# A change to a kernel

A Trainium2 kernel in raw Bass. Each change is traced through the code before it is run; then its result is given, and at the end why.

## The inputs

From the reference program:

~~~python
kernel_name = 'mk_vit_tower_d1_tok_img256_r4_248e32'
~~~

The reference program's inputs, by name, type and shape:

~~~text
x: float32 [32, 64, 64, 64]
L0_tok_ln_q_w: float32 [64]
L0_tok_ln_q_b: float32 [64]
L0_tok_Wq: float32 [64, 64]
L0_tok_ln_kv_w: float32 [64]
L0_tok_ln_kv_b: float32 [64]
L0_tok_Wkv: float32 [128, 64]
L0_tok_proj_w: float32 [64, 64]
L0_tok_proj_b: float32 [64]
L0_attn_Wx: float32 [64, 128]
L0_attn_bx: float32 [128]
L0_attn_Wbc: float32 [64, 256]
L0_attn_bbc: float32 [256]
L0_attn_Wd: float32 [64, 128]
L0_attn_bd: float32 [128]
L0_attn_Wy: float32 [128, 64]
L0_attn_by: float32 [64]
L0_ffn_w1s: float32 [255, 64]
L0_ffn_b1s: float32 [255]
L0_ffn_w2s: float32 [255, 64, 64]
L0_ffn_b2s: float32 [255, 64]
~~~

## The kernel

This version passes the check below. Parts that the changes do not touch are left out, as marked.

~~~python
import numpy as np
import concourse.bass as bass
from concourse import mybir
from contextlib import ExitStack
F32 = mybir.dt.float32
F32R = mybir.dt.float32r
ALU = mybir.AluOpType
ACT = mybir.ActivationFunctionType
AX = mybir.AxisListType
P = 128
B, C, HW = 32, 64, 64
S = 4
TH = HW // S
TOK = TH * TH
NP = S * S
HEADS = 8
HD = C // HEADS
PIX = HW * HW
TILES = B // 2
CH = 512
# ... lines 21 to 27 stand in the diff
        return ctx.enter_context(nc.psum_tensor(name, [P, CH], F32))
# ... lines 29 to 36 stand in the diff
    va = sb("va", [P, NCH, CH])
    half_px = sb("half_px", [P, TH, 2, HW])
# ... lines 39 to 43 left out
    msq = sb("msq", [P, CH])
    rkv = sb("rkv", [P, CH])
# ... lines 46 to 60 left out
    sel = sb("sel", [P, 2, 32])
    msel = sb("msel", [P, 2, 32])
# ... lines 63 to 70 stand in the diff
    LOADS, CENTRED, MASKS = 16 * 6, 8, 32
    with ExitStack() as wctx:
        wsem = lambda n: wctx.enter_context(nc.semaphore(n))
        zeroed, loaded, masks, scaled, prod, folded = (wsem(n) for n in
            ("w_zeroed", "w_loaded", "w_masks", "w_scaled", "w_prod", "w_folded"))
        with nc.Block(no_gpsimd_drain=True) as block:
            @block.sync
            def _(sp):
                for b in range(2):
                    sp.dma_start(vec[C * b:C * b + C, 0:5], A["tok_vectors"]).then_inc(loaded, 16)
                sp.dma_start(x[:, 0, :], x_v[0, :, :]).then_inc(x_in[0], 16)
                sp.wait_ge(zeroed, 2)
                for b in range(2):
# ... lines 84 to 86 left out
                    sp.dma_start(w_ld[s, :, s], w).then_inc(loaded, 16)
                    sp.dma_start(w_out[o, s], w[:, 3, :]).then_inc(loaded, 16)
# ... lines 89 to 92 left out
            def _(pool):
                g = nc.gpsimd
                n = [0]
                def step(ins):
                    ins.then_inc(masks, 1)
                    n[0] += 1
                    pool.wait_ge(masks, n[0])
                def band(view, fill_outside, lo_base, lo_pat, lo_mul, hi_base, hi_pat, hi_mul):
                    step(g.affine_select(out=view, in_=view, compare_op=ALU.is_ge, fill=fill_outside, base=lo_base,
                                         pattern=lo_pat, channel_multiplier=lo_mul))
                    step(g.affine_select(out=view, in_=view, compare_op=ALU.is_ge, fill=fill_outside, base=hi_base,
                                         pattern=hi_pat, channel_multiplier=hi_mul))
# ... lines 105 to 109 left out
                step(g.affine_select(out=cen[:, :], in_=cen[:, :], compare_op=ALU.not_equal, fill=1.0, base=0,
                                     pattern=[[-1, P]], channel_multiplier=1))
# ... lines 112 to 148 left out
            def _(pe):
# ... lines 150 to 154 left out
                nc.tensor.matmul(b_k[1][:, 1:2], w_ld[:, 2, :], vec[:, 3:4], start=True, stop=True).then_inc(prod, 1)
                pe.wait_ge(folded, 6)
                nc.tensor.matmul(b_v[0][:, 0:1], w_ld[:, 3, :], vec[:, 6:7], start=True, stop=True).then_inc(prod, 1)
    names = (
        "px_halved px_quartered pooled pooled_squared pooled_biased q_moments q_mean_sq q_var q_ln q_rstd q_product "
        "q_scaled q_ready squared moments square_sums kv_mean_sq kv_var kv_clamped kv_ln kv_rstd kv_product v_copied "
        "qk_ready scores scores_scaled scores_max scores_shifted exps exp_sum exp_recip exps_scaled weights "
        "a_spread va_ready halved quartered paired folded attn_out h1_ready")
    done = {n: sem(n) for n in names.split()}
    block = ctx.enter_context(nc.Block(no_gpsimd_drain=True))
    def live(t):
        return 0 <= t < TILES
# ... lines 167 to 172 stand in the diff
            sp.wait_ge(done["kv_product"], NCH * (t - NX + 1))
            sp.wait_ge(done["moments"], t - NX + 1)
# ... lines 175 to 180 stand in the diff
        def square(t, part):
            if not live(t):
                return
            if part == 0:
                act.wait_ge(x_in[t % NX], 16 * (t // NX + 1))
                if t > 0:
                    act.wait_ge(done["square_sums"], t)
            a.activation(x_sq[:, 2 * part:2 * part + 2, :], x[:, t % NX, 1024 * part:1024 * part + 1024].rearrange("p (j n) -> p j n", n=CH),
                         ACT.Square).then_inc(done["squared"], 1)
        def pool_square(t):
# ... lines 191 to 195 left out
            a.activation(rs2[:, TOK:2 * TOK], rs2[:, 0:TOK], ACT.Square, scale=NP ** -0.5).then_inc(done["pooled_squared"], 1)
# ... lines 197 to 262 left out
        for t in range(TILES + 2):
# ... lines 264 to 281 left out
            square(t, 1)
            copy_v(t - 1, 5)
# ... lines 284 to 289 stand in the diff
        H2 = TH // 2
        def halve(t, h):
            if not live(t):
                return
            pool.wait_ge(x_in[t % NX], 16 * (t // NX + 1))
            v = x[:, t % NX, :].rearrange("p (h s w) -> p h s w", s=S, w=HW)
            s = slice(H2 * h, H2 * h + H2)
            if t > 0:
                pool.wait_ge(done["px_quartered"], 2 * (t - 1) + h + 1)
            g.tensor_tensor(half_px[:, s, :, :], v[:, s, 0:2, :], v[:, s, 2:4, :], ALU.add).then_inc(done["px_halved"], 1)
        def quarter(t, h):
# ... lines 301 to 303 left out
            pool.wait_ge(done["px_halved"], 2 * t + h + 1)
            if t > 0:
                pool.wait_ge(done["pooled"], t)
            g.tensor_tensor(quarter_px[:, s, :], half_px[:, s, 0, :], half_px[:, s, 1, :], ALU.add).then_inc(done["px_quartered"], 1)
# ... lines 308 to 316 left out
        def fold_row(t, e):
# ... lines 318 to 324 left out
            g.tensor_tensor(dst, p1[:, :, :, 0, :], p1[:, :, :, 1, :], ALU.add).then_inc(done["quartered"], 1)
        def fold_pairs(t):
# ... lines 327 to 332 left out
            g.tensor_tensor(pre3[:, :, :], p2[:, :, 0:2], p2[:, :, 2:4], ALU.add).then_inc(done["paired"], 1)
        def fold_last(t):
            if not live(t):
                return
            pool.wait_ge(done["paired"], t + 1)
# ... lines 338 to 344 stand in the diff
            quarter(t, 0)
            halve(t, 1)
# ... lines 347 to 351 left out
    @block.vector
    def _(v):
        d = nc.vector
        def slot(n):
# ... lines 356 to 431 left out
        def weigh(t):
# ... lines 433 to 438 left out
            for h in range(2):
                d.tensor_tensor(hs(a_sb, h), hs(b_s, h), hb(rc, h), ALU.mult).then_inc(done["weights"], 1)
        def q_var(t):
# ... lines 442 to 444 left out
            d.scalar_tensor_tensor(rq[:, :], rq[:, :], -1.0, b_x[:, TOK:2 * TOK], ALU.mult, ALU.add).then_inc(done["q_var"], 1)
        def q_scale(t):
# ... lines 447 to 452 left out
            d.tensor_tensor(qs[:, :], b_x[:, 0:TOK], rq[:, :], ALU.mult).then_inc(done["q_scaled"], 1)
        def finish(t):
            if not live(t):
                return
            v.wait_ge(done["attn_out"], t + 1)
# ... lines 458 to 472 stand in the diff
            va_mul(t - 3, 4)
# ... lines 474 to 479 stand in the diff
            scale_exps(t - 2)
            va_mul(t - 3, 6)
# ... lines 482 to 485 left out
            va_mul(t - 3, 7)
# ... lines 487 to 492 stand in the diff
        def kv(t, n):
# ... lines 494 to 496 left out
            if n == 0:
                pe.wait_ge(x_in[t % NX], 16 * (t // NX + 1))
            m = NCH * t + n
            if m > 1:
                pe.wait_ge(done["qk_ready"], m - 1)
                pe.wait_ge(done["v_copied"], m - 1)
# ... lines 503 to 505 left out
            mm(b_k[i][HI, :], w_kv[HI, 0, HI], px(t, j, HI), start=True, stop=True).then_inc(done["kv_product"], 1)
# ... lines 507 to 547 left out
        def q_moments(t):
# ... lines 549 to 553 left out
            mm(b_x[:, :], avg_px[:, :], rs2[:, :], start=True, stop=True).then_inc(done["q_moments"], 1)
        def q_mm(t):
# ... lines 556 to 558 left out
            mm(b_x[:, 0:TOK], gq[:, :], rs2[:, 0:TOK], start=True, stop=True).then_inc(done["q_product"], 1)
        def out_mm(t):
# ... lines 561 to 563 left out
            if t + 3 < TILES:
                pe.wait_ge(done["kv_mean_sq"], t + 4)
            else:
# ... lines 567 to 584 stand in the diff
            spread(t - 2, 1)
            kv(t, 0)
            scores(t - 1, 1)
            q_mm(t)
# ... lines 589 to 600 stand in the diff
BLK = 128
TOKENS = B * TOK
NBLK = (TOKENS + GRP * (BLK - 1)) // BLK
NBLK += -NBLK % 8
X0, P0, H0, ID0 = 0, 64, 76, 140
KT = 7
# ... lines 607 to 635 stand in the diff
    right, left = (sb(n, [P, QC]) for n in ("right", "left"))
    grp = sb("grp", [P, QC])
    group_no, region = sb("group_no", [P, GRP]), sb("region", [P, GRP])
    hot = sb("hot", [P, QC + 1, GRP], BF16)
    tri, one = sb("tri", [P, P], BF16), sb("one", [P, P], BF16)
    base = sb("base", [P, 2, GRP])
    rank, slot, slot_i = sb("rank", [P, QC, GRP]), sb("slot", [P, QC]), sb("slot_i", [P, 2, QC], I32)
    fill = sb("fill", [P, ROW])
    iop, ones = sb("iop", [P, 1]), sb("ones", [P, GRP])
    count, blocks, block_end, ended, steps_on = (sb(n, [P, GRP]) for n in ("count", "blocks", "block_end", "ended", "steps_on"))
    blocks_i, lead, lead_on = sb("blocks_i", [P, GRP], I32), sb("lead", [P, GRP + 1]), sb("lead_on", [P, GRP])
    block_group, block_row, block_lead = (sb(n, [P, 1]) for n in ("block_group", "block_row", "block_lead"))
# ... lines 648 to 683 stand in the diff
            sp.dma_start(dst, src).then_inc(table, 16)
            n += 16
        sp.wait_ge(consts, CONST_ALL)
        spare = rows_d[SPARE * BLK:SPARE * BLK + BLK, :]
        sp.dma_start(spare, fill[:, :]).then_inc(filled, 16)
        w2 = A["w2T"]
# ... lines 690 to 714 left out
        sp.wait_ge(filled, 16)
        heads = rows_d[0:SPARE * BLK, :].rearrange("(g r) c -> g (r c)", g=GRP)
        pads = spare[0:BLK - 1, :].rearrange("(o r) c -> o (r c)", o=1)
        sp.dma_start(heads[:, 0:(BLK - 1) * ROW], pads.broadcast_to([GRP, (BLK - 1) * ROW])).then_inc(filled, 16)
        sp.wait_ge(filled, 32)
        table_loads[0] = n
    @block.gpsimd
    def _(pool):
        g = nc.gpsimd
        n = [0]
        def step(ins):
            ins.then_inc(consts, 1)
            n[0] += 1
# ... lines 728 to 736 stand in the diff
        step(g.iota(base[:, 0, :], pattern=[[REG * BLK, GRP]], base=BLK - 1, channel_multiplier=0, allow_small_or_imprecise_dtypes=True))
        step(g.memset(tri[:, :], 1.0))
        step(g.affine_select(out=tri[:, :], in_=tri[:, :], compare_op=ALU.is_ge, fill=0.0, base=-1, pattern=[[1, P]], channel_multiplier=-1))
        step(g.memset(one[:, :], 1.0))
        step(g.memset(ones[:, :], 1.0))
        step(g.iota(iop[:, :], pattern=[[0, 1]], base=0, channel_multiplier=1, allow_small_or_imprecise_dtypes=True))
        step(g.memset(fill[:, :], 0.0))
        step(g.iota(fill[:, ID0:ID0 + 1].bitcast(I32), pattern=[[0, 1]], base=TOKENS, channel_multiplier=0))
        step(g.memset(wt[:, :, 6, :], 0.0))
        v = wt[:, :, 6, :]
        step(g.affine_select(out=v, in_=v, compare_op=ALU.not_equal, fill=1.0, base=-(H0 - 16), pattern=[[0, GRP], [-1, C]], channel_multiplier=1))
# ... lines 748 to 750 left out
        def done(ins):
            ins.then_inc(weights, 1)
# ... lines 753 to 775 left out
        def scatter(c):
# ... lines 777 to 781 left out
            for k in range(QC):
                g.indirect_dma_start(rows_d, bass.IndirectOffsetOnAxis(ap=slot_i[:, c % 2, k:k + 1], axis=0), pay[:, c % 2, k, :], None).then_inc(scattered[c % 2], 16)
        for c in range(CHN):
            path_weights(c)
            scatter(c)
# ... lines 787 to 798 stand in the diff
            i = 2 * c + k
            act.wait_ge(centred2, i + 1)
            if i > 0:
                act.wait_ge(var2, i)
            a.activation(sq2[:, :], b_l2[:, 0:TOK], ACT.Square).then_inc(squared2, 1)
        def log_var2(c, k):
# ... lines 805 to 807 left out
            act.wait_ge(var2, i + 1)
            if i > 0:
                act.wait_ge(norm2, i)
            a.activation(r2[:, :], b_l2[:, TOK:2 * TOK], ACT.Ln, bias=eps[:, :]).then_inc(ln2, 1)
        def recip_std2(c, k):
            if not live(c):
                return
            act.wait_ge(ln2, 2 * c + k + 1)
# ... lines 816 to 889 left out
        def keep_x(c, k):
# ... lines 891 to 893 left out
            if c > 1:
                act.wait_ge(scattered[c % 2], 16 * QC * (c // 2))
            a.activation(turned_rows(c, k, X0), b_t[:, 0:TOK].rearrange("p (f b c) -> p f b c", f=2, b=2), ACT.Copy).then_inc(x_kept, 1)
        def keep_logits(c, k, b):
            if not live(c):
                return
            act.wait_ge(logits, 2 * c + k + 1)
# ... lines 901 to 903 left out
            a.activation(lg[:, c % 2, n:n + 2, :], b_g[:, b, :].rearrange("p (f n) -> p f n", f=2), ACT.Copy).then_inc(logits_kept, 1)
        def path_mags(c):
# ... lines 906 to 909 left out
            if c > 1:
                act.wait_ge(scattered[c % 2], 16 * QC * (c // 2))
# ... lines 912 to 918 stand in the diff
            delta_exp(t - 2, 1)
            recip_std2(t - 1, 0)
# ... lines 921 to 946 left out
            square2(t, 0)
            log_var3(t - 2, 1)
# ... lines 949 to 978 stand in the diff
                return
            i = 2 * c + k
            v.wait_ge(rstd2, i + 1)
            if i > 1:
                v.wait_ge(proj_c, i - 1)
                v.wait_ge(proj_d, i - 1)
            d.tensor_tensor(xn2[:, i % 2, :], b_l2[:, 0:TOK], r2[:, :], ALU.mult).then_inc(norm2, 1)
        def gate(c, k):
            if not live(c):
                return
            i = 2 * c + k
            v.wait_ge(proj_bx, i + 1)
            v.wait_ge(one_minus, i + 1)
            d.scalar_tensor_tensor(two(om[:, i % 2, :]), b_p2[:, :, 0:TOK], b_p[:, 1:2], two(om[:, i % 2, :]), ALU.add, ALU.mult).then_inc(gated, 1)
# ... lines 993 to 1047 left out
        def one_hot(c):
# ... lines 1049 to 1057 left out
            d.tensor_tensor(hot[:, 0:QC, :], grp[:, :].rearrange("p (n o) -> p n o", o=1).broadcast_to([P, QC, GRP]),
                            group_no[:, :].rearrange("p (o g) -> p o g", o=1).broadcast_to([P, QC, GRP]), ALU.is_equal).then_inc(hot_ready, 1)
        def slots(c):
# ... lines 1061 to 1064 left out
            d.tensor_tensor(rank[:, :, :], b_t[:, 0:QC * GRP].rearrange("p (n g) -> p n g", g=GRP),
                            base[:, q, :].rearrange("p (o g) -> p o g", o=1).broadcast_to([P, QC, GRP]), ALU.add).then_inc(ranks_used, 1)
            d.tensor_tensor(base[:, 1 - q, :], b_t[:, QC * GRP:(QC + 1) * GRP], base[:, q, :], ALU.add).then_inc(ranks_used, 1)
            v.wait_ge(ranks_used, 2 * c + 2)
            d.tensor_tensor(rank[:, :, :], rank[:, :, :], hot[:, 0:QC, :], ALU.mult).then_inc(rank_hot, 1)
            v.wait_ge(rank_hot, c + 1)
            if c > 1:
                v.wait_ge(scattered[c % 2], 16 * QC * (c // 2))
# ... lines 1073 to 1079 stand in the diff
            normalise3(t - 2, 0)
            choose_rest(t - 3)
            normalise2(t - 1, 1)
            gate(t - 1, 0)
# ... lines 1084 to 1093 left out
        def step(ins):
            ins.then_inc(steps, 1)
            n[0] += 1
            v.wait_ge(steps, n[0])
        total = base[:, CHN % 2, :]
# ... lines 1099 to 1123 left out
    def _(pe):
        mm = nc.tensor.matmul
# ... lines 1126 to 1132 left out
        def spread2(c, k):
            if not live(c):
                return
            pe.wait_ge(squared2, 2 * c + k + 1)
            mm(b_l2[:, TOK:2 * TOK], avg[:, :], sq2[:, :], start=True, stop=True).then_inc(var2, 1)
        def project_bx(c, k):
            if not live(c):
                return
            i = 2 * c + k
            pe.wait_ge(norm2, i + 1)
            if i > 0:
                pe.wait_ge(h2_ready, i)
            for at, kind in ((0, 1), (TOK, 0)):
                for b in range(2):
                    j = mm(b_p2[:, b, at:at + TOK], w_p[half(b), kind, :], xn2[half(b), i % 2, :], start=True, stop=True)
            j.then_inc(proj_bx, 1)
        def project_c(c, k):
# ... lines 1150 to 1152 left out
            pe.wait_ge(driven, i + 1)
            for b in range(2):
                j = mm(b_p2[:, b, 0:TOK], w_p[half(b), 2, :], xn2[half(b), i % 2, :], start=True, stop=True)
            j.then_inc(proj_c, 1)
        def project_d(c, k):
# ... lines 1158 to 1166 stand in the diff
            for b in range(2):
                j = mm(b_d[:, TOK * b:TOK * b + TOK], w_d[:, b, :], xn2[:, i % 2, :], start=True, stop=True)
            j.then_inc(proj_d, 1)
        def project_y(c, k):
            if not live(c):
                return
            pe.wait_ge(gated_y, 2 * c + k + 1)
            if 2 * c + k == 0:
                pe.wait_ge(consts, CONST_LN)
            i = 2 * c + k
            for b in range(2):
                mm(b_p2[half(b), 0, TOK:2 * TOK], w_y[:, :], y[:, TOK * b:TOK * b + TOK], start=True, stop=False)
            mm(b_p2[:, 0, TOK:2 * TOK], ident[:, :], h1[:, TOK * i:TOK * i + TOK], start=False, stop=True).then_inc(y_out, 1)
# ... lines 1180 to 1202 left out
        def centre3(c, k):
            if not live(c):
                return
            i = 2 * c + k
            pe.wait_ge(h2_ready, i + 1)
            if i > 0:
                pe.wait_ge(norm3, i)
            mm(b_l3[:, 0:TOK], cen[:, :], h2[:, i % 2, :], start=True, stop=True).then_inc(centred3, 1)
# ... lines 1211 to 1215 left out
        def score(c, k):
# ... lines 1217 to 1222 left out
            else:
                pe.wait_ge(parts, 10)
                pe.wait_ge(consts, CONST_ROUTE)
# ... lines 1226 to 1230 left out
            j.then_inc(logits, 1)
        def ranks(c):
# ... lines 1233 to 1237 left out
            n = (QC + 1) * GRP
            mm(b_t[:, 0:n], tri[:, :], flat, start=True, stop=False)
# ... lines 1240 to 1246 stand in the diff
            project_c(t - 2, 1)
            spread2(t - 1, 1)
            turn_x(t - 3, 1)
            project_y(t - 2, 1)
            score(t - 2, 0)
            centre3(t - 2, 1)
            project_bx(t - 1, 0)
# ... lines 1254 to 1267 left out
        for at, col in ((0, block_group), (P, block_row), (2 * P, block_lead)):
# ... lines 1269 to 1271 left out
def mix_blocks(nc, ctx, block, routed, wt, gid, row0, ident, rows_d, out_d):
    def sb(name, shape, dt=F32):
        return ctx.enter_context(nc.sbuf_tensor(name, shape, dt))
    def sem(name):
        return ctx.enter_context(nc.semaphore(name))
# ... lines 1277 to 1292 left out
    tables_ready, scattered, table, logits_kept, table_loads = routed
# ... lines 1294 to 1297 left out
    def steps_of(eng, step, skew, ahead=0):
# ... lines 1299 to 1326 left out
        def step(k, j):
            m = TURN * k + j
            for h in range(2):
                if there(m):
                    b, i = 2 * m + h, 2 * j + h
                    v.wait_ge(weighed, m + 1)
                    if due(b - RING + 1):
                        v.wait_ge(turned_a, b - RING + 1)
                        v.wait_ge(turned_b, b - RING + 1)
                    d.tensor_tensor(xs[:, i % RING, :, :], rows[:, i, X0:X0 + C].rearrange("p (o c) -> p o c", o=1).broadcast_to([P, UNITS, C]),
                                    rows[:, i, P0:P0 + UNITS].rearrange("p (u o) -> p u o", o=1).broadcast_to([P, UNITS, C]), ALU.mult).then_inc(scaled, 1)
                if there(m - 1):
                    b, i = 2 * m - 2 + h, (2 * j - 2 + h) % ROWS
                    v.wait_ge(turned_b, b + 1)
                    if due(m - 2):
                        v.wait_ge(mixed, m - 2)
                    d.tensor_copy(xsT[:, i % RING, 4:KT, :], turned[h][1][:, 0:3 * P].rearrange("p (u n) -> p u n", u=3)).then_inc(kept_b, 1)
            if there(m - 2):
                v.wait_ge(mixed, m - 1)
                if due(m - 3):
                    v.wait_ge(back, m - 3)
                d.tensor_copy(oT[:, j % 2, :], ob[j % 2][:, 0:P]).then_inc(mixed_kept, 1)
# ... lines 1349 to 1355 left out
        def step(k, j):
            m = TURN * k + j
            if there(m + 1):
                n = (j + 1) % TURN
                q = k if j + 1 < TURN else k + 1
                for i in (2 * n, 2 * n + 1):
                    act.wait_ge(rows_in[i], 16 * (q + 1))
                a.activation(rows[:, 2 * n:2 * n + 2, P0:P0 + UNITS], rows[:, 2 * n:2 * n + 2, P0:P0 + UNITS], ACT.Gelu).then_inc(weighed, 1)
            for h in range(2):
                if there(m):
                    b, i = 2 * m + h, 2 * j + h
                    g = act.value_load(gid[0:1, b:b + 1] if isinstance(b, int) else gid[0:1, bass.ds(b, 1)], min_val=0, max_val=GRP - 1)
                    if due(m - 1):
                        act.wait_ge(mixed, m - 1)
                    a.activation(w_cur[:, i % RING, :, :], wt[:, bass.ds(g, 1), :, :].rearrange("p o k c -> p (o k) c"), ACT.Copy).then_inc(w_kept, 1)
                    act.wait_ge(turned_a, b + 1)
                    a.activation(xsT[:, i % RING, 0:4, :], turned[h][0][:, :].rearrange("p (u n) -> p u n", u=4), ACT.Copy).then_inc(kept_a, 1)
            if there(m - 2):
                i = (2 * j - 4) % ROWS
                act.wait_ge(back, m - 1)
                q = k if j >= 2 else k - 1
                if due(q):
                    act.wait_ge(written[i], 16 * q)
                    act.wait_ge(written[i + 1], 16 * q)
                a.activation(orow[:, i:i + 2, :], rb[j % 2][:, 0:P].rearrange("p (b c) -> p b c", b=2), ACT.Copy).then_inc(back_kept, 1)
        steps_of(act, step, 2, 1)
    @block.tensor
    def _(pe):
        mm = nc.tensor.matmul
        def step(k, j):
            m = TURN * k + j
            for h in range(2):
                if there(m):
                    b, i = 2 * m + h, 2 * j + h
                    pe.wait_ge(scaled, b + 1)
                    if due(b - 1):
                        pe.wait_ge(kept_a, b - 1)
                    for u in range(4):
                        t = nc.tensor.transpose(turned[h][0][:, P * u:P * u + P], xs[:, i % RING, 2 * u:2 * u + 2, :].rearrange("p a c -> p (a c)"), ident[:, :])
                    t.then_inc(turned_a, 1)
                    if due(b - 1):
                        pe.wait_ge(kept_b, b - 1)
                    for u in range(2):
                        nc.tensor.transpose(turned[h][1][:, P * u:P * u + P], xs[:, i % RING, 8 + 2 * u:10 + 2 * u, :].rearrange("p a c -> p (a c)"), ident[:, :])
                    pe.wait_ge(weighed, m + 1)
                    nc.tensor.transpose(turned[h][1][:, 2 * P:3 * P], rows[:, i, 16:ROW], ident[:, :]).then_inc(turned_b, 1)
            if there(m - 1):
                i = (2 * j - 2) % RING
                pe.wait_ge(kept_a, 2 * m)
                pe.wait_ge(kept_b, 2 * m)
                pe.wait_ge(w_kept, 2 * m)
                if due(m - 2):
                    pe.wait_ge(mixed_kept, m - 2)
                for u in range(KT):
                    for h in range(2):
                        t = mm(ob[(j + 1) % 2][C * h:C * h + C, 0:P], w_cur[:, i + h, u, :], xsT[:, i + h, u, :], start=u == 0, stop=u == KT - 1)
                t.then_inc(mixed, 1)
            if there(m - 2):
                pe.wait_ge(mixed_kept, m - 1)
                if due(m - 3):
                    pe.wait_ge(back_kept, m - 3)
                nc.tensor.transpose(rb[j % 2][:, 0:P], oT[:, j % 2, :], ident[:, :]).then_inc(back, 1)
        pe.wait_ge(tables_ready, 2)
        pe.wait_ge(logits_kept, 4 * CHN)
# ... lines 1420 to 1429 left out
            pool.wait_ge(written[i], 16 * TURNS)
def program(nc, A, out):
# ... lines 1432 to 1445 stand in the diff
        return [node]
    return [node] + preorder(2 * node + 1, level + 1) + preorder(2 * node + 2, level + 1)
_INS = ["x", "L0_attn_Wy", "L0_attn_by", "L0_ffn_b2s"]
def kernel(**inputs):
    import concourse.bacc as bacc
    from concourse.bass_utils import run_bass_kernel_spmd
    arrays = {n: np.ascontiguousarray(inputs[n]) for n in _INS}
    order = preorder()
    arrays["tok_weights"] = np.ascontiguousarray(np.concatenate([np.asarray(inputs["L0_tok_" + n]) for n in ("Wq", "Wkv", "proj_w")]).T)
# ... lines 1455 to 1461 left out
    A = {n: nc.dram_tensor("in_" + n, a.shape, mybir.dt.from_np(a.dtype), kind="ExternalInput").ap() for n, a in arrays.items()}
# ... lines 1463 to 1466 left out
~~~

## The check

Each version is built for the chip and then run in the instruction-level simulator with its race detector on. The run must end, and the outputs must be finite and agree with the reference within bounds. A version can fail by a data race, a semaphore race, a deadlock, NaN or inf, wrong values, a read of memory that it has not written, or a refusal by the build. The simulator fills memory that was never written with NaN and refuses most reads of bytes that still belong to an earlier tile.

## Change 1, to the kernel above

~~~diff
--- before.py
+++ after.py
@@ -21,7 +21,43 @@
 NCH = PIX // CH
 ORDER = [0, 4, 2, 6, 1, 5, 3, 7]
 EPS = 1e-5
-def tokenizer(nc, ctx, A, h1, avg, cen):
+NX = 3
+N_ST = 128
+DELTA_TOP = 80.0
+BF16 = mybir.dt.bfloat16
+def front(nc, ctx, banks, x):
+    f = {}
+    for slot, parts in ((1, (("w_p", (4, N_ST), F32), ("w_d", (2, N_ST), F32), ("w_y", (C,), F32), ("b_p", (5,), F32), ("top_d", (1,), F32), ("top", (1,), F32),
+                             ("eps", (1,), F32), ("part_on", (3,), F32), ("xn2", (2, TOK), F32), ("mag", (2 * TOK,), F32), ("decay", (2, 2 * TOK), F32),
+                             ("om", (2, 2 * TOK), F32))),
+                        (2, (("w1", (256,), F32), ("b1", (256,), F32), ("b1_rest", (256,), F32), ("b1_part", (3, 256), BF16), ("b1_sel", (3, 256), BF16),
+                             ("b1_sum", (256,), BF16), ("sq2", (TOK,), F32), ("r2", (TOK,), F32), ("drive", (2 * TOK,), F32), ("states", (2 * TOK,), F32),
+                             ("y", (2 * TOK,), F32))),
+                        (0, (("lg", (2, 8, 256), F32),))):
+        at = 0
+        for name, shape, dt in parts:
+            n = int(np.prod(shape))
+            words = n // 2 if dt == BF16 else n
+            v = x[:, slot, at:at + words]
+            at += words
+            if dt == BF16:
+                v = v.bitcast(BF16)
+            if len(shape) == 2:
+                v = v.rearrange("p (a b) -> p a b", b=shape[1])
+            if len(shape) == 3:
+                v = v.rearrange("p (a b c) -> p a b c", b=shape[1], c=shape[2])
+            f[name] = v
+    f["proj"] = banks.enter_context(nc.psum_tensor("s_proj", [P, 2, CH], F32))
+    for n in ("delta", "ln2"):
+        f["bank_" + n] = banks.enter_context(nc.psum_tensor("s_" + n, [P, CH], F32))
+    for n in ("zeroed loaded negated parts mask centred2 squared2 var2 ln2 rstd2 norm2 proj_bx proj_c proj_d "
+              "below_top exp_delta softplus decayed one_minus gated driven scanned gated_y").split():
+        f["is_" + n] = ctx.enter_context(nc.semaphore("r_" + n))
+    return f
+LOADS, ZEROED = 16 * 12, 5
+def half(b):
+    return slice(C * b, C * b + C)
+def tokenizer(nc, ctx, A, h1, avg, cen, x, f):
     def sb(name, shape, dt=F32):
         return ctx.enter_context(nc.sbuf_tensor(name, shape, dt))
     def bank(name):
@@ -29,8 +65,6 @@
     def sem(name):
         return ctx.enter_context(nc.semaphore(name))
     x_v = A["x"].rearrange("(t b) c h w -> t (b c) (h w)", b=2)
-    NX = 3
-    x = sb("x_px", [P, NX, PIX])
     x_sq = sb("x_sq", [P, NCH, CH])
     v_sb = sb("v_sb", [P, 2, NCH, CH])
     qk = sb("qk", [P, NCH, CH])
@@ -63,8 +97,8 @@
     e_f = va[:, 0:2, :].rearrange("p a (b m) -> p (a b) m", m=P)
     e_sw = sb("e_sw", [P, NCH, P])
     eps = sb("eps", [P, 1])
-    b_k = [bank(f"b_k{i}") for i in range(2)]
-    b_v = [bank(f"b_v{i}") for i in range(2)]
+    b_k = [f["proj"][:, i, :] for i in range(2)]
+    b_v = [f["bank_delta"], f["bank_ln2"]]
     b_a = [bank(f"b_a{i}") for i in range(2)]
     b_s, b_x = bank("b_s"), bank("b_x")
     x_in = [sem(f"x_in{i}") for i in range(NX)]
@@ -167,6 +201,13 @@
     def px(t, j, s=slice(0, P)):
         return x[s, t % NX, CH * j:CH * j + CH]
     LO, HI = slice(0, C), slice(C, P)
+    def slot_free(eng, tile):
+        eng.wait_ge(done["kv_product"], NCH * (tile + 1))
+        eng.wait_ge(done["moments"], tile + 1)
+        eng.wait_ge(done["squared"], 4 * (tile + 1))
+        eng.wait_ge(done["px_halved"], 2 * (tile + 1))
+    b_p2, b_d, b_l2 = f["proj"], f["bank_delta"], f["bank_ln2"]
+    two = lambda a: a.rearrange("p (b t) -> p b t", b=2)
     @block.sync
     def _(sp):
         for t in range(NX, TILES):
@@ -175,6 +216,22 @@
             sp.wait_ge(done["squared"], 4 * (t - NX + 1))
             sp.wait_ge(done["px_halved"], 2 * (t - NX + 1))
             sp.dma_start(x[:, t % NX, :], x_v[t, :, :]).then_inc(x_in[t % NX], 16)
+        loaded = f["is_loaded"]
+        slot_free(sp, TILES - 3)
+        w = A["scan_weights"].rearrange("c (k n) -> c k n", k=4)
+        for b in range(2):
+            sp.dma_start(f["w_p"][half(b), :, :], w).then_inc(loaded, 16)
+        sp.dma_start(f["b_p"][:, 0:4], A["scan_biases"]).then_inc(loaded, 16)
+        for b in range(2):
+            sp.dma_start(f["b_p"][half(b), 4:5], A["L0_attn_by"].rearrange("(c o) -> c o", o=1)).then_inc(loaded, 16)
+        sp.dma_start(f["w_y"][:, :], A["L0_attn_Wy"]).then_inc(loaded, 16)
+        sp.wait_ge(f["is_zeroed"], ZEROED)
+        slot_free(sp, TILES - 2)
+        for b in range(2):
+            sp.dma_start(f["w_d"][half(b), b, :], w[:, 3, :]).then_inc(loaded, 16)
+        for b in range(2):
+            sp.dma_start(f["b1"][C * b:C * b + 3, 0:NODES], A["b1r"].broadcast_to([3, NODES])).then_inc(loaded, 16)
+            sp.dma_start(f["w1"][half(b), 0:NODES], A["w1T"]).then_inc(loaded, 16)
     @block.scalar
     def _(act):
         a = nc.scalar
@@ -284,6 +341,34 @@
             kv_clamp(t - 1)
             copy_v(t - 1, 6)
             q_mean(t)
+        mag, sq2, r2, b_p, eps2 = (f[n] for n in "mag sq2 r2 b_p eps".split())
+        act.wait_ge(f["is_zeroed"], ZEROED)
+        act.wait_ge(f["is_centred2"], 1)
+        a.activation(sq2[:, :], b_l2[:, 0:TOK], ACT.Square).then_inc(f["is_squared2"], 1)
+        act.wait_ge(f["is_var2"], 1)
+        a.activation(r2[:, :], b_l2[:, TOK:2 * TOK], ACT.Ln, bias=eps2[:, :]).then_inc(f["is_ln2"], 1)
+        act.wait_ge(f["is_ln2"], 1)
+        a.activation(r2[:, :], r2[:, :], ACT.Exp, scale=-0.5).then_inc(f["is_rstd2"], 1)
+        act.wait_ge(f["is_negated"], 1)
+        act.wait_ge(f["is_proj_d"], 1)
+        a.activation(mag[:, :], b_d[:, :], ACT.Relu, scale=-1.0, bias=f["top_d"][:, :]).then_inc(f["is_below_top"], 1)
+        act.wait_ge(f["is_below_top"], 1)
+        a.activation(mag[:, :], mag[:, :], ACT.Exp, scale=-1.0, bias=f["top"][:, :]).then_inc(f["is_exp_delta"], 1)
+        act.wait_ge(f["is_exp_delta"], 1)
+        a.activation(mag[:, :], mag[:, :], ACT.Ln, bias=1.0).then_inc(f["is_softplus"], 1)
+        act.wait_ge(f["is_softplus"], 1)
+        a.activation(f["decay"][:, 0, :], mag[:, :], ACT.Exp, scale=-1.0).then_inc(f["is_decayed"], 1)
+        act.wait_ge(f["is_centred2"], 2)
+        a.activation(sq2[:, :], b_l2[:, 0:TOK], ACT.Square).then_inc(f["is_squared2"], 1)
+        act.wait_ge(f["is_decayed"], 1)
+        a.activation(f["om"][:, 0, :], f["decay"][:, 0, :], ACT.Identity, scale=-1.0, bias=1.0).then_inc(f["is_one_minus"], 1)
+        act.wait_ge(f["is_var2"], 2)
+        act.wait_ge(f["is_norm2"], 1)
+        a.activation(r2[:, :], b_l2[:, TOK:2 * TOK], ACT.Ln, bias=eps2[:, :]).then_inc(f["is_ln2"], 1)
+        act.wait_ge(f["is_ln2"], 2)
+        a.activation(r2[:, :], r2[:, :], ACT.Exp, scale=-0.5).then_inc(f["is_rstd2"], 1)
+        act.wait_ge(f["is_centred2"], 3)
+        a.activation(sq2[:, :], b_l2[:, 0:TOK], ACT.Square).then_inc(f["is_squared2"], 1)
     @block.gpsimd
     def _(pool):
         g = nc.gpsimd
@@ -338,7 +423,16 @@
             if t > 0:
                 pool.wait_ge(done["attn_out"], t)
             g.tensor_tensor(pre4[:, :], pre3[:, :, 0], pre3[:, :, 1], ALU.add).then_inc(done["folded"], 1)
+        def part_masks():
+            part_on, mask = f["part_on"], f["is_mask"]
+            slot_free(pool, TILES - 3)
+            g.memset(part_on[:, :], 0.0).then_inc(mask, 1)
+            for b in range(2):
+                pool.wait_ge(mask, b + 1)
+                g.affine_select(out=part_on[:, :], in_=part_on[:, :], compare_op=ALU.not_equal, fill=1.0, base=-C * b, pattern=[[-1, 3]], channel_multiplier=1).then_inc(mask, 1)
         for t in range(TILES + 4):
+            if t == TILES + 1:
+                part_masks()
             halve(t, 0)
             fold_row(t - 4, 0)
             fold_rows(t - 4, 1)
@@ -458,15 +552,71 @@
             v.wait_ge(done["pooled_biased"], t + 1)
             dst = h1[:, TOK * t:TOK * t + TOK]
             d.tensor_tensor(dst, b_x[:, 0:TOK], dst, ALU.add).then_inc(done["h1_ready"], 1)
+        def zero_front():
+            zeroed = f["is_zeroed"]
+            slot_free(v, TILES - 2)
+            d.memset(f["w_d"][:, :, :], 0.0).then_inc(zeroed, 1)
+            d.memset(f["b1"][:, :], 0.0).then_inc(zeroed, 1)
+            d.memset(f["eps"][:, :], EPS).then_inc(zeroed, 1)
+            d.memset(f["top"][:, :], DELTA_TOP).then_inc(zeroed, 1)
+            d.memset(f["w1"][:, NODES:256], 0.0).then_inc(zeroed, 1)
+        def delta_limit():
+            v.wait_ge(f["is_loaded"], LOADS)
+            d.tensor_scalar(f["top_d"][:, :], f["b_p"][:, 3:4], -1.0, DELTA_TOP, ALU.mult, ALU.add).then_inc(f["is_negated"], 1)
+        def bias_parts(first):
+            b1, rest, part, sel, total, parts = (f[n] for n in "b1 b1_rest b1_part b1_sel b1_sum is_parts".split())
+            if first:
+                d.tensor_copy(part[:, 0, :], b1[:, :]).then_inc(parts, 1)
+                v.wait_ge(parts, 1)
+                d.tensor_tensor(rest[:, :], b1[:, :], part[:, 0, :], ALU.subtract).then_inc(parts, 1)
+                v.wait_ge(parts, 2)
+                d.tensor_copy(part[:, 1, :], rest[:, :]).then_inc(parts, 1)
+                v.wait_ge(parts, 3)
+                d.tensor_tensor(rest[:, :], rest[:, :], part[:, 1, :], ALU.subtract).then_inc(parts, 1)
+                return
+            v.wait_ge(parts, 4)
+            d.tensor_copy(part[:, 2, :], rest[:, :]).then_inc(parts, 1)
+            v.wait_ge(parts, 5)
+            v.wait_ge(f["is_mask"], 3)
+            for i in range(3):
+                d.tensor_scalar(sel[:, i, :], part[:, i, :], f["part_on"][:, i:i + 1], None, ALU.mult).then_inc(parts, 1)
+            v.wait_ge(parts, 8)
+            d.tensor_tensor(total[:, :], sel[:, 0, :], sel[:, 1, :], ALU.add).then_inc(parts, 1)
+            v.wait_ge(parts, 9)
+            d.tensor_tensor(total[:, :], total[:, :], sel[:, 2, :], ALU.add).then_inc(parts, 1)
+        def normalise_first(i):
+            v.wait_ge(f["is_rstd2"], i + 1)
+            d.tensor_tensor(f["xn2"][:, i, :], b_l2[:, 0:TOK], f["r2"][:, :], ALU.mult).then_inc(f["is_norm2"], 1)
+        def scan_first():
+            om, decay, drive, states, y, b_p = (f[n] for n in "om decay drive states y b_p".split())
+            v.wait_ge(f["is_proj_bx"], 1)
+            v.wait_ge(f["is_one_minus"], 1)
+            d.scalar_tensor_tensor(two(om[:, 0, :]), b_p2[:, :, 0:TOK], b_p[:, 1:2], two(om[:, 0, :]), ALU.add, ALU.mult).then_inc(f["is_gated"], 1)
+            v.wait_ge(f["is_gated"], 1)
+            d.scalar_tensor_tensor(two(drive[:, :]), b_p2[:, :, TOK:2 * TOK], b_p[:, 0:1], two(om[:, 0, :]), ALU.add, ALU.mult).then_inc(f["is_driven"], 1)
+            v.wait_ge(f["is_driven"], 1)
+            v.wait_ge(f["is_decayed"], 1)
+            for b in range(2):
+                s = slice(TOK * b, TOK * b + TOK)
+                d.tensor_tensor_scan(states[:, s], decay[:, 0, s], drive[:, s], 0.0, ALU.mult, ALU.add).then_inc(f["is_scanned"], 1)
+            v.wait_ge(f["is_scanned"], 2)
+            v.wait_ge(f["is_proj_c"], 1)
+            d.scalar_tensor_tensor(two(y[:, :]), b_p2[:, :, 0:TOK], b_p[:, 2:3], two(states[:, :]), ALU.add, ALU.mult).then_inc(f["is_gated_y"], 1)
         for t in range(TILES + 4):
+            first = t == TILES + 2
             qk_mul(t - 2, 5)
             va_mul(t - 3, 0)
             va_mul(t - 3, 1)
+            if first:
+                delta_limit()
+                bias_parts(True)
             qk_mul(t - 2, 6)
             q_var(t - 1)
             qk_mul(t - 2, 7)
             va_mul(t - 3, 2)
             va_mul(t - 3, 3)
+            if first:
+                normalise_first(0)
             scale_scores(t - 2)
             q_scale(t - 1)
             scores_max(t - 2)
@@ -474,6 +624,8 @@
             shift_scores(t - 2)
             qk_mul(t - 1, 0)
             va_mul(t - 3, 5)
+            if first:
+                bias_parts(False)
             qk_mul(t - 1, 1)
             sum_exps(t - 2)
             qk_mul(t - 1, 2)
@@ -487,6 +639,11 @@
             pool_last(t)
             qk_mul(t - 1, 4)
             kv_var(t - 1)
+            if t == TILES:
+                zero_front()
+            if first:
+                normalise_first(1)
+                scan_first()
     @block.tensor
     def _(pe):
         mm = nc.tensor.matmul
@@ -567,18 +724,62 @@
                 pe.wait_ge(done["kv_var"], TILES)
                 pe.wait_ge(done["h1_ready"], t)
             mm(b_x[:, 0:TOK], w_out[:, :], pre4[:, :], start=True, stop=True).then_inc(done["attn_out"], 1)
+        def centre_first(i):
+            if i > 0:
+                pe.wait_ge(f["is_norm2"], i)
+            else:
+                pe.wait_ge(done["v_copied"], NCH * TILES)
+                pe.wait_ge(done["h1_ready"], 3)
+            mm(b_l2[:, 0:TOK], cen[:, :], h1[:, TOK * i:TOK * i + TOK], start=True, stop=True).then_inc(f["is_centred2"], 1)
+        def variance_first(i):
+            pe.wait_ge(f["is_squared2"], i + 1)
+            mm(b_l2[:, TOK:2 * TOK], avg[:, :], f["sq2"][:, :], start=True, stop=True).then_inc(f["is_var2"], 1)
+        def delta_first(i):
+            if i == 0:
+                pe.wait_ge(f["is_loaded"], LOADS)
+            else:
+                pe.wait_ge(f["is_below_top"], i)
+            pe.wait_ge(f["is_norm2"], i + 1)
+            for b in range(2):
+                j = mm(b_d[:, TOK * b:TOK * b + TOK], f["w_d"][:, b, :], f["xn2"][:, i, :], start=True, stop=True)
+            j.then_inc(f["is_proj_d"], 1)
+        def inputs_first():
+            pe.wait_ge(done["qk_ready"], NCH * TILES)
+            pe.wait_ge(f["is_norm2"], 1)
+            for at, kind in ((0, 1), (TOK, 0)):
+                for b in range(2):
+                    j = mm(b_p2[:, b, at:at + TOK], f["w_p"][half(b), kind, :], f["xn2"][half(b), 0, :], start=True, stop=True)
+            j.then_inc(f["is_proj_bx"], 1)
+        def outputs_first():
+            pe.wait_ge(f["is_driven"], 1)
+            for b in range(2):
+                j = mm(b_p2[:, b, 0:TOK], f["w_p"][half(b), 2, :], f["xn2"][half(b), 0, :], start=True, stop=True)
+            j.then_inc(f["is_proj_c"], 1)
         for t in range(TILES + 4):
             kv(t - 1, 1)
             mean(t - 1)
             kv(t - 1, 2)
+            if t == TILES + 2:
+                delta_first(0)
             spread(t - 3, 3)
             kv(t - 1, 3)
             out_mm(t - 4)
+            if t == TILES + 1:
+                centre_first(0)
+            if t == TILES + 2:
+                centre_first(1)
+                inputs_first()
+                variance_first(1)
+                centre_first(2)
+                delta_first(1)
+                outputs_first()
             kv(t - 1, 4)
             square_sum(t - 1)
             scores(t - 1, 0)
             kv(t - 1, 5)
             spread(t - 2, 0)
+            if t == TILES + 1:
+                variance_first(0)
             kv(t - 1, 6)
             q_moments(t)
             kv(t - 1, 7)
@@ -589,12 +790,9 @@
             spread(t - 2, 2)
 I32 = mybir.dt.int32
 U32 = mybir.dt.uint32
-BF16 = mybir.dt.bfloat16
-N_ST = 128
 NODES = 255
 LEVELS = 8
 NT = TILES * 4
-DELTA_TOP = 80.0
 ROW = 144
 UNITS = 12
 GRP = 32
@@ -607,29 +805,15 @@
 REG = TOKENS // BLK + 1
 SPARE = GRP * REG
 CHN, QC = TILES // 2, 8
-def scan_and_route(nc, ctx, banks, A, h1, avg, cen, wt, gid, row0, ident, rows_d):
+def scan_and_route(nc, ctx, banks, A, h1, avg, cen, f, wt, gid, row0, ident, rows_d):
     def sb(name, shape, dt=F32):
         return ctx.enter_context(nc.sbuf_tensor("r_" + name, shape, dt))
     def sem(name):
         return ctx.enter_context(nc.semaphore("r_" + name))
-    w_p = sb("w_p", [P, 4, N_ST])
-    w_d = sb("w_d", [P, 2, N_ST])
-    w_y = sb("w_y", [P, C])
-    b_p = sb("b_p", [P, 5])
-    top_d, top = sb("top_d", [P, 1]), sb("top", [P, 1])
-    w1 = sb("w1", [P, 256])
-    b1 = sb("b1", [P, 256])
-    b1_rest = sb("b1_rest", [P, 256])
-    b1_part = sb("b1_part", [P, 3, 256], BF16)
-    b1_sel = sb("b1_sel", [P, 3, 256], BF16)
-    b1_sum = sb("b1_sum", [P, 256], BF16)
-    part_on = sb("part_on", [P, 3])
-    eps = sb("eps", [P, 1])
-    sq2, r2, sq3, r3 = (sb(n, [P, TOK]) for n in ("sq2", "r2", "sq3", "r3"))
-    xn2, xn3, h2 = (sb(n, [P, 2, TOK]) for n in ("xn2", "xn3", "h2"))
-    mag, drive, states, y = (sb(n, [P, 2 * TOK]) for n in ("mag", "drive", "states", "y"))
-    decay, om = (sb(n, [P, 2, 2 * TOK]) for n in ("decay", "om"))
-    lg = sb("lg", [P, 2, QC, 256])
+    w_p, w_d, w_y, b_p, top_d, top, w1, b1_sum, eps = (f[n] for n in "w_p w_d w_y b_p top_d top w1 b1_sum eps".split())
+    sq2, r2, xn2, mag, drive, states, y, decay, om, lg = (f[n] for n in "sq2 r2 xn2 mag drive states y decay om lg".split())
+    sq3, r3 = (sb(n, [P, TOK]) for n in ("sq3", "r3"))
+    xn3, h2 = (sb(n, [P, 2, TOK]) for n in ("xn3", "h2"))
     pay = sb("pay", [P, 2, QC, ROW])
     bits = sb("bits", [P, 2, LEVELS - 1, QC])
     pw = sb("pw", [P, 2, QC, 2])
@@ -648,36 +832,26 @@
     lead_row = sb("lead_row", [1, P])
     def bank(name, n=1):
         return banks.enter_context(nc.psum_tensor("s_" + name, [P, n, CH], F32))
-    b_p2, b_g = bank("proj", 2), bank("logits", 2)
-    b_d, b_l2, b_l3, b_t = (bank(n)[:, 0, :] for n in ("delta", "ln2", "ln3", "turn"))
-    zeroed, loaded, consts, negated, parts, filled, table, wt_ready = (sem(n) for n in "zeroed loaded consts negated parts filled table wt_ready".split())
-    centred2, squared2, var2, ln2, rstd2, norm2 = (sem(n + "2") for n in "centred squared var ln rstd norm".split())
+    b_p2, b_d, b_l2, b_g = f["proj"], f["bank_delta"], f["bank_ln2"], bank("logits", 2)
+    b_l3, b_t = (bank(n)[:, 0, :] for n in ("ln3", "turn"))
+    consts, filled, table, wt_ready = (sem(n) for n in "consts filled table wt_ready".split())
+    parts, centred2, squared2, var2, ln2, rstd2, norm2, proj_bx, proj_c, proj_d = (f["is_" + n] for n in
+        "parts centred2 squared2 var2 ln2 rstd2 norm2 proj_bx proj_c proj_d".split())
+    below_top, exp_delta, softplus, decayed, one_minus, gated, driven, scanned, gated_y = (f["is_" + n] for n in
+        "below_top exp_delta softplus decayed one_minus gated driven scanned gated_y".split())
     centred3, squared3, var3, ln3, rstd3, norm3 = (sem(n + "3") for n in "centred squared var ln rstd norm".split())
-    proj_bx, proj_c, proj_d = (sem("proj_" + n) for n in ("bx", "c", "d"))
-    below_top, exp_delta, softplus, decayed, one_minus, gated, driven, scanned, gated_y, y_out, h2_ready = (sem(n) for n in
-        "below_top exp_delta softplus decayed one_minus gated driven scanned gated_y y_out h2_ready".split())
+    y_out, h2_ready = sem("y_out"), sem("h2_ready")
     h_rows, h_kept, x_rows, x_kept, logits, logits_kept = (sem(n) for n in "h_rows h_kept x_rows x_kept logits logits_kept".split())
     chosen, magnitudes, grouped, hot_ready, ranked, ranks_used, rank_hot, slotted, slots_ready, weights, steps, group_row, tables_ready = (sem(n) for n in
         "chosen magnitudes grouped hot_ready ranked ranks_used rank_hot slotted slots_ready weights steps group_row tables_ready".split())
     scattered = [sem(f"scattered{q}") for q in range(2)]
     block = ctx.enter_context(nc.Block(no_gpsimd_drain=True))
-    LOADS, ZEROED = 16 * 12, 5
-    CONST_LN, CONST_MASKS, CONST_ROUTE, CONST_ALL = 2, 5, 14, 18
+    CONST_LN, CONST_ROUTE, CONST_ALL = 2, 11, 15
     def live(c):
         return 0 <= c < CHN
-    def half(b):
-        return slice(C * b, C * b + C)
     table_loads = [0]
     @block.sync
     def _(sp):
-        w = A["scan_weights"].rearrange("c (k n) -> c k n", k=4)
-        for b in range(2):
-            sp.dma_start(w_p[half(b), :, :], w).then_inc(loaded, 16)
-        sp.dma_start(w_y[:, :], A["L0_attn_Wy"]).then_inc(loaded, 16)
-        sp.wait_ge(zeroed, ZEROED)
-        for b in range(2):
-            sp.dma_start(w_d[half(b), b, :], w[:, 3, :]).then_inc(loaded, 16)
-            sp.dma_start(b1[C * b:C * b + 3, 0:NODES], A["b1r"].broadcast_to([3, NODES])).then_inc(loaded, 16)
         n = 0
         def ld(dst, src):
             nonlocal n
@@ -728,9 +902,6 @@
             pool.wait_ge(consts, n[0])
         step(g.memset(ident[:, :], 0.0))
         step(g.affine_select(out=ident[:, :], in_=ident[:, :], compare_op=ALU.not_equal, fill=1.0, base=0, pattern=[[-1, P]], channel_multiplier=1))
-        step(g.memset(part_on[:, :], 0.0))
-        for b in range(2):
-            step(g.affine_select(out=part_on[:, :], in_=part_on[:, :], compare_op=ALU.not_equal, fill=1.0, base=-C * b, pattern=[[-1, 3]], channel_multiplier=1))
         step(g.memset(hot[:, QC, :], 0.0))
         step(g.iota(group_no[:, :], pattern=[[1, GRP]], base=0, channel_multiplier=0, allow_small_or_imprecise_dtypes=True))
         step(g.iota(region[:, :], pattern=[[REG * BLK, GRP]], base=BLK - 1, channel_multiplier=0, allow_small_or_imprecise_dtypes=True))
@@ -787,12 +958,6 @@
     @block.scalar
     def _(act):
         a = nc.scalar
-        act.preload_act_table_set("natural_log_exp_and_others")
-        act.dma_start(b_p[:, 0:4], A["scan_biases"]).then_inc(loaded, 16)
-        for b in range(2):
-            act.dma_start(b_p[half(b), 4:5], A["L0_attn_by"].rearrange("(c o) -> c o", o=1)).then_inc(loaded, 16)
-            act.dma_start(w1[half(b), 0:NODES], A["w1T"]).then_inc(loaded, 16)
-        act.wait_ge(zeroed, ZEROED)
         def square2(c, k):
             if not live(c):
                 return
@@ -912,7 +1077,7 @@
                 act.wait_ge(weights, 9 * (c - 1))
             a.activation(pay[:, q, :, P0:P0 + 6], lg[:, q, :, 0:6], ACT.Abs).then_inc(magnitudes, 1)
             a.activation(pw[:, q, :, :], lg[:, q, :, 6:8], ACT.Abs).then_inc(magnitudes, 1)
-        for t in range(CHN + 3):
+        for t in range(2, CHN + 3):
             recip_std3(t - 3, 1)
             delta_kept(t - 2, 1)
             log_var2(t - 1, 0)
@@ -949,30 +1114,6 @@
     @block.vector
     def _(v):
         d = nc.vector
-        d.memset(w_d[:, :, :], 0.0).then_inc(zeroed, 1)
-        d.memset(b1[:, :], 0.0).then_inc(zeroed, 1)
-        d.memset(eps[:, :], EPS).then_inc(zeroed, 1)
-        d.memset(top[:, :], DELTA_TOP).then_inc(zeroed, 1)
-        d.memset(w1[:, NODES:256], 0.0).then_inc(zeroed, 1)
-        v.wait_ge(loaded, LOADS)
-        d.tensor_scalar(top_d[:, :], b_p[:, 3:4], -1.0, DELTA_TOP, ALU.mult, ALU.add).then_inc(negated, 1)
-        v.wait_ge(zeroed, ZEROED)
-        v.wait_ge(negated, 1)
-        n = [0]
-        def part(ins):
-            ins.then_inc(parts, 1)
-            n[0] += 1
-            v.wait_ge(parts, n[0])
-        part(d.tensor_copy(b1_part[:, 0, :], b1[:, :]))
-        part(d.tensor_tensor(b1_rest[:, :], b1[:, :], b1_part[:, 0, :], ALU.subtract))
-        part(d.tensor_copy(b1_part[:, 1, :], b1_rest[:, :]))
-        part(d.tensor_tensor(b1_rest[:, :], b1_rest[:, :], b1_part[:, 1, :], ALU.subtract))
-        part(d.tensor_copy(b1_part[:, 2, :], b1_rest[:, :]))
-        v.wait_ge(consts, CONST_MASKS)
-        for i in range(3):
-            part(d.tensor_scalar(b1_sel[:, i, :], b1_part[:, i, :], part_on[:, i:i + 1], None, ALU.mult))
-        part(d.tensor_tensor(b1_sum[:, :], b1_sel[:, 0, :], b1_sel[:, 1, :], ALU.add))
-        part(d.tensor_tensor(b1_sum[:, :], b1_sum[:, :], b1_sel[:, 2, :], ALU.add))
         two = lambda a: a.rearrange("p (b t) -> p b t", b=2)
         def normalise2(c, k):
             if not live(c):
@@ -1073,7 +1214,9 @@
             d.tensor_reduce(slot[:, :], rank[:, :, :], AX.X, ALU.add).then_inc(slotted, 1)
             v.wait_ge(slotted, c + 1)
             d.tensor_copy(slot_i[:, q, :], slot[:, :]).then_inc(slots_ready, 1)
-        for t in range(CHN + 3):
+        normalise2(1, 0)
+        gate(0, 1)
+        for t in range(2, CHN + 3):
             drive_in(t - 2, 1)
             scan(t - 2, 1)
             gate_y(t - 2, 1)
@@ -1158,9 +1301,6 @@
             if not live(c):
                 return
             i = 2 * c + k
-            if i == 0:
-                pe.wait_ge(loaded, LOADS)
-                pe.wait_ge(negated, 1)
             pe.wait_ge(norm2, i + 1)
             if i > 0:
                 pe.wait_ge(below_top, i)
@@ -1240,7 +1380,12 @@
             for s in range(1, QC + 1):
                 j = mm(b_t[:, GRP * s:n], one[:, :], flat[:, 0:n - GRP * s], start=False, stop=s == QC)
             j.then_inc(ranked, 1)
-        for t in range(CHN + 3):
+        spread2(1, 0)
+        project_y(0, 0)
+        project_d(1, 0)
+        project_bx(0, 1)
+        centre3(0, 0)
+        for t in range(2, CHN + 3):
             centre2(t - 1, 1)
             spread3(t - 2, 0)
             turn_h(t - 3, 1)
@@ -1432,14 +1577,17 @@
     rows_d = nc.dram_tensor("rows_by_group", ((SPARE + 1) * BLK, ROW), F32, kind="Internal").ap()
     with ExitStack() as top:
         h1, avg, cen = (top.enter_context(nc.sbuf_tensor(n, [P, w], F32)) for n, w in (("h1", TILES * TOK), ("avg", P), ("cen", P)))
+        x = top.enter_context(nc.sbuf_tensor("x_px", [P, NX, PIX], F32))
+        banks = ExitStack()
+        f = front(nc, top, banks, x)
         with ExitStack() as ctx:
-            tokenizer(nc, ctx, A, h1, avg, cen)
+            tokenizer(nc, ctx, A, h1, avg, cen, x, f)
         wt = top.enter_context(nc.sbuf_tensor("wt", [P, GRP, KT, C], F32))
         gid, row0 = (top.enter_context(nc.sbuf_tensor(n, [1, P], I32)) for n in ("gid", "row0"))
         ident = top.enter_context(nc.sbuf_tensor("ident", [P, P], F32))
         with ExitStack() as ctx:
-            with ExitStack() as banks:
-                block, routed = scan_and_route(nc, ctx, banks, A, h1, avg, cen, wt, gid, row0, ident, rows_d)
+            block, routed = scan_and_route(nc, ctx, banks, A, h1, avg, cen, f, wt, gid, row0, ident, rows_d)
+            banks.close()
             mix_blocks(nc, ctx, block, routed, wt, gid, row0, ident, rows_d, out)
 def preorder(node=0, level=0):
     if level == LEVELS - 1:
~~~

### Trace

1. Hunks in order.
- Globals NX, N_ST, DELTA_TOP and BF16 now stand at the top; only NX is new as a global. `front` carves views out of `x` slots 1, 2 and 0, opens four PSUM banks, and makes 23 `r_` semaphores. Module-level `LOADS, ZEROED = 16 * 12, 5` and `half`.
- `tokenizer` takes `x, f`. Its own `x_px` goes, and `b_k`, `b_v` alias the front banks.
- `slot_free`, `b_p2`, `b_d`, `b_l2` and `two` are added.
- SP: twelve parameter DMAs on `is_loaded` after the tile loop.
- ACT: a tail for parts of items 0, 1 and 2.
- Pool: `part_masks` at t = 17.
- Vector: `zero_front` at t = 16; `delta_limit`, `bias_parts`, `normalise_first`, `scan_first` at t = 18.
- PE: `centre_first`, `variance_first`, `delta_first`, `inputs_first`, `outputs_first` at t = 17 and 18.
- `scan_and_route`: buffers, banks and semaphores come from `f`; the setup is removed; consts counts drop by 3; ACT, Vector and PE loops start at t = 2, with peeled calls on Vector and PE.
- `program` allocates `x` and `banks` at the top.

2. Do the views fit their slots of 4096 words? TOK is 16*16 = 256. Slot 1: 512+256+64+5+1+1+1+3+512+512+1024+1024 = 3915. Slot 2: 768 + 384 + 384 + 128 + 256 + 256 + 3*512 = 3712. Slot 0: 2*8*256 = 4096 exactly. All fit.

3. Are the slots empty when written? Tile 13 sits in slot 13 % 3 = 1, tile 14 in slot 2, tile 15 in slot 0. `slot_free(sp, TILES - 3)` waits kv_product 112, moments 14, squared 56, px_halved 28. `slot_free(v, TILES - 2)` waits 120, 15, 60, 30. These are the four counts that SP waits for before it reloads a slot, with tile in place of t - NX. `zero_front` touches `eps` and `top` in slot 1, which tile 14's counts cover. `lg` in slot 0 is used only in the later block.

4. PSUM: front takes 2+1+1 = 4 banks and the tokenizer `b_a` 2, `b_s`, `b_x`: 8 in all. Scan adds logits 2, ln3, turn: 8 again. The tokenizer's banks close before scan opens its own. In bare tensor sizes, SBUF grows by 49152 - 46892 = 2260 bytes in the scan phase; the total cannot be formed from the printed lines.

5. Reused banks: `b_l2` was `b_v[1]`. `centre_first(0)` waits `v_copied` >= 128, so every V copy is done, and h1_ready 3 covers its operands. `b_d` is written after `is_norm2`, which follows that wait. `inputs_first` waits `qk_ready` 128 before writing `proj`. No bank conflict found.

6. The handover to t = 2: front's ACT gives squared2 3, ln2 2, rstd2 2, below_top 1, decayed 1, one_minus 1. The ACT loop prints `square2(t, 0)` and `log_var3(t - 2, 1)` as its last lines, so its old t = 1 ended with square2(1,0), which is item 2. PE gives centred2 3, var2 2, proj_d 2, proj_bx 1, proj_c 1; then `spread2(1, 0)` needs squared2 3, and `project_d(1, 0)` needs norm2 3 and below_top 2. ACT's `delta_kept(t - 2, 1)` at t = 2 appears to supply the latter (body left out). The producer of `h2_ready` is left out. The peeled order shows no visible cycle.

7. Consts: three pool steps went, so 5, 14, 18 become gone, 11, 15; `CONST_LN` 2 precedes them. The mask now has `is_mask` with a total of 1+2 = 3, and Vector waits 3. `parts` runs 4, then 5, 8, 9, 10, and `score` waits 10. These agree.

8. Loads: SP issues w_p 2, scan_biases 1, by 2, w_y 1, which is 6 DMAs or 96. After `is_zeroed` 5 and the slot wait it issues w_d 2, b1 2, w1 2, another 96, total 192. Consumers: `v.wait_ge(f["is_loaded"], LOADS)` in `delta_limit` and `pe.wait_ge(f["is_loaded"], LOADS)` in `delta_first`. Which LOADS? Both functions are nested in `tokenizer`, and `tokenizer` itself still assigns `LOADS, CENTRED, MASKS = 16 * 6, 8, 32`. Python resolves the closure to that enclosing local, so the value is 96. The global 16 * 12 is shadowed, and neither consumer waits for 192.

9. What follows from 96? All twelve DMAs add to one semaphore, and SP does not wait for the first six before issuing the last six; the waits between them concern `is_zeroed` and the slot counts only. The Trainium skill, on the DMA page, says each DMA's 16 increments come from engines finishing independently, that completion is not FIFO per issuing engine, and that two DMAs in flight on one semaphore can fill each other's count. So >= 96 can be met by increments of w_d, b1 or w1 while part of w_p, b_p or w_y is outstanding. That wait can be met by different sets of increments.

10. The data side: after `delta_limit`, `bias_parts(True)` runs `d.tensor_copy(part[:, 0, :], b1[:, :])`. Does another wait order the `b1` DMA ahead of it? `zero_front` orders the memset before the DMA, not the DMA before the copy. `is_negated` is Vector's own. Nothing else follows `is_loaded`. PE's read of `w_d` in `delta_first(0)` is exposed in the same way: its `is_norm2` wait brings only Vector's knowledge. So unordered accesses to `b1` and `w_d` exist too, behind the ambiguous wait in program order.

11. Does the scan block mend it? Its waits on loaded were removed from `project_d` and Vector, so the full 192 is never awaited by a printed line. Values would probably come out right in the simulated timing, because the DMAs are issued well before t = 18; wrong values are thus unlikely to be what is met first.

12. Forecast: failure, from the shadowed `LOADS`. The wait for 96 on a semaphore that receives 192 from unordered DMAs is reached before the reads of `b1` and `w_d`, so a semaphore race is expected first. A data race on `b1` or `w_d` is the close second, and would come first if the detector counted one queue's DMAs as finishing in order.

Verdict before the run: it fails with a semaphore race (chance of passing: 6 in 100).

### Result

The version failed with a semaphore race.

~~~text
SemaphoreRace: DVE (I-2843) waits for semaphore $101 r_loaded >= 96, which can be met by SP (I-253) (incremented it to 16), SP (I-254) (incremented it to 32), SP (I-255) (incremented it to 48), SP (I-256) (incremented it to 64), SP (I-257) (incremented it to 80), SP (I-258) (incremented it to 96) and also by SP (I-264) (incremented it to 112), SP (I-265) (incremented it to 128), SP (I-266) (incremented it to 144), SP (I-267) (incremented it to 160), SP (I-268) (incremented it to 176), SP (I-269) (incremented it to 192): on hardware the wait may pass after either.
~~~

## Trying a fix

Steps 8 and 9 found it. DVE (I-2843) is `delta_limit`'s wait on `r_loaded`: 96 is the `LOADS` local to `tokenizer`, yet SP (I-253) to (I-258) and SP (I-264) to (I-269) add 192. Both front consumers need a total that no local shadows.

~~~diff
--- before.py
+++ after.py
@@ -55,5 +55,5 @@
         f["is_" + n] = ctx.enter_context(nc.semaphore("r_" + n))
     return f
-LOADS, ZEROED = 16 * 12, 5
+FRONT_LOADS, ZEROED = 16 * 12, 5
 def half(b):
     return slice(C * b, C * b + C)
@@ -562,5 +562,5 @@
             d.memset(f["w1"][:, NODES:256], 0.0).then_inc(zeroed, 1)
         def delta_limit():
-            v.wait_ge(f["is_loaded"], LOADS)
+            v.wait_ge(f["is_loaded"], FRONT_LOADS)
             d.tensor_scalar(f["top_d"][:, :], f["b_p"][:, 3:4], -1.0, DELTA_TOP, ALU.mult, ALU.add).then_inc(f["is_negated"], 1)
         def bias_parts(first):
@@ -737,5 +737,5 @@
         def delta_first(i):
             if i == 0:
-                pe.wait_ge(f["is_loaded"], LOADS)
+                pe.wait_ge(f["is_loaded"], FRONT_LOADS)
             else:
                 pe.wait_ge(f["is_below_top"], i)
~~~

At 192 the wait needs all sixteen increments of all twelve DMAs, so no other set can meet it, and `b1` and `w_d` have landed before Vector and PE read them. The tokenizer's own 96 stays. SP's last six DMAs wait only for `is_zeroed` and the slot counts, which come before t = 18, so no cycle appears. The remaining risk is the handover to t = 2, where the producer of `h2_ready` is left out and may have been masked. A pass is likelier than not. Chance of passing: 77 in 100.

The patched version passed the check.

The pass confirms that with `FRONT_LOADS` in both waits the counted set is unambiguous, and that no further fault stops the simulated run; the patched version was not run on a chip. This cures the fault and takes back no part of the change: Vector and PE now wait for the last six loads as well, which they read. The forecast's doubt about `h2_ready` rested on left-out lines, and the run showed no fault there.

## Why change 1 failed

By Python scoping, a name used in a nested function resolves to the enclosing function's local before the module's. The waits' former home, `scan_and_route`, held its own `LOADS, ZEROED = 16 * 12, 5`, which protected them.

On a chip the result could be wrong: the DMA page of the Trainium skill says only the full count proves that data landed. `bias_parts` could read `b1` early, since even an exact first 96 does not cover its load.

The trace in hindsight. The forecast was right. Steps 8 and 9 decided it and hold: the name resolves to the enclosing 96, and the wait is ambiguous.

Step 10's unordered reads of `b1` and `w_d` are closed in the patched version by the same two waits. It keeps the rest of the change, so for the checker it settles the doubts left in steps 4 and 6, of which step 6 rested on left-out bodies (`delta_kept`, the producer of `h2_ready`). Step 11's guess that values would come out right was not tested, since the race was reported first.

To carry over. When code that waits on a named count is moved into another function, resolve that name in its new scope and compare the value with the increments that the wait must count; any other increment must be ordered after the wait or after the counted ones. An enclosing local of the same name silently shadows a module constant.
